# A change to a kernel

A Trainium2 kernel in raw Bass. Each change is traced through the code before it is run; then its result is given, and at the end why.

## The inputs

The reference program's inputs, by name, type and shape:

~~~text
x: float32 [8, 128, 128]
ctx_1024: float32 [8, 77, 128]
mask_1x1xSxS2_bk1: bool [1, 1, 128, 77]
L0_attn_ln_gamma: float32 [128]
L0_attn_ln_beta: float32 [128]
L0_attn_w_qkv: float32 [128, 384]
L0_attn_b_qkv: float32 [384]
L0_attn_w_out: float32 [128, 128]
L0_attn_b_out: float32 [128]
L0_xattn_Wq: float32 [128, 128]
L0_xattn_Wkv: float32 [128, 256]
L0_xattn_Wp: float32 [128, 128]
L0_xattn_bp: float32 [128]
L0_xattn_ln_g: float32 [8]
L0_xattn_ln_b: float32 [8]
L0_ffn_gate_w: float32 [8, 128]
L0_ffn_down_w: float32 [8, 64, 128]
L0_ffn_down_b: float32 [8, 64]
L0_ffn_up_w: float32 [8, 128, 64]
L0_ffn_up_b: float32 [8, 128]
L1_attn_ln_w: float32 [128]
L1_attn_ln_b: float32 [128]
L1_attn_r_w1: float32 [128, 64]
L1_attn_r_b1: float32 [64]
L1_attn_r_w2: float32 [64, 1]
L1_attn_r_b2: float32 [1]
L1_attn_Wq: float32 [128, 128]
L1_attn_bq: float32 [128]
L1_attn_Wk: float32 [128, 128]
L1_attn_bk: float32 [128]
L1_attn_Wv: float32 [128, 128]
L1_attn_bv: float32 [128]
L1_attn_Wo: float32 [128, 128]
L1_attn_bo: float32 [128]
L1_attn_in_w: float32 [128, 512]
L1_attn_conv_w: float32 [256, 4]
L1_attn_conv_b: float32 [256]
L1_attn_xproj_w: float32 [256, 40]
L1_attn_dt_w: float32 [8, 256]
L1_attn_dt_b: float32 [256]
L1_attn_A_log: float32 [256, 16]
L1_attn_Dp: float32 [256]
L1_attn_out_w: float32 [256, 128]
L1_xattn_W_q: float32 [128, 128]
L1_xattn_W_k: float32 [128, 128]
L1_xattn_W_v: float32 [128, 128]
L1_xattn_W_o: float32 [128, 128]
L1_ffn_gate_w: float32 [128, 8]
L1_ffn_Wg: float32 [8, 128, 256]
L1_ffn_Wu: float32 [8, 128, 256]
L1_ffn_Wd: float32 [8, 256, 128]
~~~

## The kernel

This version passes the check below. Parts that the changes do not touch are left out, as marked.

~~~python
from contextlib import ExitStack
import math
import numpy as np
import concourse.bass as bass
from concourse import mybir
F32 = mybir.dt.float32
BF16 = mybir.dt.bfloat16
U8 = mybir.dt.uint8
ALU = mybir.AluOpType
ACT = mybir.ActivationFunctionType
AX = mybir.AxisListType
B, T, D = 8, 128, 128
H, HD = 16, 8
G = 4
J = H // G
NU = B * G
NC = 77
VW = 32
HB = B // 2
E0, BN = 8, 64
KSEL = T // 4
TS = T - KSEL
DC, DS, DTR = 4, 16, 8
DIN = 2 * D
NH = DIN // 128
# ... lines 26 to 30 left out
class Ring:
    def __init__(self, banks, full, copied, jobs):
        self.banks, self.full, self.copied, self.jobs = banks, full, copied, jobs
        self.index = {name: n for n, name in enumerate(jobs)}
        self.filled = self.emptied = 0
    def fill(self, pe, name):
        n, size = self.filled, len(self.banks)
        assert self.jobs[n] == name, (self.jobs[n], name)
        if n >= size:
            pe.wait_ge(self.copied, n - size + 1)
        self.filled += 1
        return self.banks[n % size]
    def take(self, reader, name):
        n = self.emptied
        assert self.jobs[n] == name, (self.jobs[n], name)
        reader.wait_ge(self.full, n + 1)
        self.emptied += 1
        return self.banks[n % len(self.banks)]
    def wait_copied(self, eng, *names):
        eng.wait_ge(self.copied, max(self.index[n] for n in names) + 1)
    def drain(self, pe):
        if self.filled:
            pe.wait_ge(self.copied, self.filled)
# ... lines 54 to 62 left out
class Attention:
    def __init__(self, sem, name, nk, scale, kM, V, Wo, XB, Xout, masked=False):
        self.nk, self.scale, self.kM, self.V = nk, scale, kM, V
# ... lines 66 to 94 left out
ACT_JOBS = (["ctxT.0", "ctxT.1", "x0T.0", "x0T.1", "q1.0", "k1.0", "q1.1", "k1.1"]
            + ["x1T.0", "down3T", "up3T", "gate3T", "x1T.1", "k2.0", "k2.1", "q2T.0", "q2T.1"]
            + ["x2T.0"] + [f"hid.{t}.{c}" for c in range(2) for t in range(4)]
            + ["xnT.0", "xnT.1", "router.0", "router.1", "srow.0", "srow.1", "W5T", "xprojT", "Wdt.0", "Wdt.1", "k5.0", "k5.1", "v5.0", "v5.1", "xpT.0", "xpT.1"]
            + ["qa", "ka", "permT.0", "permT.1"] + [f"conv.{h}.{c}" for h in range(2) for c in range(2)]
            + [f"delta.{h}.{c}" for h in range(2) for c in range(2)] + [f"z.{h}.{c}" for h in range(2) for c in range(2)]
# ... lines 101 to 107 stand in the diff
        _build(nc, ctx, a, out)
def _build(nc, ctx, a, out):
    def sb(name, shape, dt=F32):
        return ctx.enter_context(nc.sbuf_tensor(name, shape, dt))
    def sem(name):
        return ctx.enter_context(nc.semaphore(name))
    PS = ctx.enter_context(nc.psum_tensor("PS", [128, 8, 512], F32))
    ident = sb("ident", [128, 128])
    identb = sb("identb", [128, 128], BF16)
    before = sb("before", [128, 128])
    after = sb("after", [128, 128])
    colnum = sb("colnum", [128, 128])
# ... lines 120 to 128 stand in the diff
    table_out = sb("table_out", [128, 8])
    gamma1 = sb("gamma1", [128, 1]); beta1 = sb("beta1", [128, 1])
    Wqkv1 = sb("Wqkv1", [128, 3 * D]); bqk1 = sb("bqk1", [128, 2]); bv1 = sb("bv1", [128, D])
    Wo1 = sb("Wo1", [128, D]); bo1 = sb("bo1", [128, D])
    Wq2 = sb("Wq2", [128, D]); Wkv2 = sb("Wkv2", [128, 2 * D]); Wp2 = sb("Wp2", [128, D]); bp2 = sb("bp2", [128, D])
# ... lines 134 to 152 left out
    inw4 = sb("inw4", [128, 2 * DIN]); convw = sb("convw", [128, DIN, DC]); convb = sb("convb", [128, NH])
    convin = sb("convin", [128, DC, DIN])
    xprojT = sb("xprojT", [DTR, NH, 128])
    Wdt = sb("Wdt", [128, NH, DIN])
    xproj = sb("xproj", [128, NH, DTR + 2 * DS]); dtw = sb("dtw", [DTR, DIN]); dtb = sb("dtb", [128, NH])
    Alog = sb("Alog", [128, NH, DS]); Aneg = sb("Aneg", [128, NH, DS]); Dp = sb("Dp", [128, NH])
    outw4 = sb("outw4", [128, NH, D])
    gate6 = sb("gate6", [128, E1])
    X = [sb(f"X{i}", [128, B, D]) for i in range(2)]
    XH = sb("XH", [128, B, D])
    XB = sb("XB", [128, B, D])
    xT = sb("xT", [128, B, T])
    ctxT = sb("ctxT", [128, B, NC])
    qT = sb("qT", [128, B, T])
    big = sb("big", [128, J * B * T + B * H * VW])
    kM1 = big[:, 0:J * B * T].rearrange("p (j b t) -> p j b t", j=J, b=B)
    V1 = big[:, J * B * T:].rearrange("p (b h w) -> p b h w", b=B, h=H)
    kM2 = sb("kM2", [128, J, B, NC]); V2full = sb("V2", [128, B * H * VW]); V2 = V2full[0:NC].rearrange("p (b h w) -> p b h w", b=B, h=H)
    kM5 = sb("kM5", [128, J, B, NC]); V5 = sb("V5", [NC, B, H, VW])
    mb1 = sb("mb1", [128, J]); sc2 = sb("sc2", [128, J]); sh2 = sb("sh2", [128, J]); mb4 = sb("mb4", [128, J])
    qc = sb("qc", [128, B, D]); sq = sb("sq", [128, B, D])
# ... lines 174 to 176 left out
    att = sb("att", [128, 2 * H * T])
    PT = att[:].rearrange("p (i g j t) -> p i g j t", i=2, g=G, j=J)
    mxp = sb("mxp", [128, 3, G, 32]); negsel = sb("negsel", [128, J, T], BF16); selc = sb("selc", [128, J])
# ... lines 180 to 188 left out
    dring = Ring([4, 5, 6, 7], sem("dve_bank_full"), sem("dve_bank_copied"), DVE_JOBS)
# ... lines 190 to 192 left out
    def event(name):
        if name not in ev:
            ev[name] = sem(name)
        return ev[name]
# ... lines 197 to 211 left out
    loads = {
# ... lines 213 to 236 left out
        "bc4": [(posbias[TS:T, :], row(a["L1_attn_bo"], KSEL))],
        "ssm": [(inw4[:], a["L1_attn_in_w"]),
                (convw[:], a["L1_attn_conv_w"].rearrange("(o n) c -> o n c", o=1).to_broadcast([128, DIN, DC])),
                (convb[:], a["L1_attn_conv_b"].rearrange("(h p) -> p h", p=128)),
                (xproj[:], a["L1_attn_xproj_w"].rearrange("(h p) n -> p h n", p=128)),
# ... lines 242 to 255 left out
    W768 = B * TS
    du = untransposed[:].rearrange("p (h n) -> p h n", h=NH)
    xc = V2full[:, 0:NH * W768].rearrange("p (h n) -> p h n", h=NH)
    zs = V2full[:, NH * W768:2 * NH * W768].rearrange("p (h n) -> p h n", h=NH)
    delta = big[:, 0:2 * W768].rearrange("p (h n) -> p h n", h=NH)
    def spare(t):
        return t[:].rearrange("p b d -> p (b d)")[:, 0:W768]
# ... lines 263 to 276 stand in the diff
    sp_relu = big[:, 8 * W768:10 * W768].rearrange("p (h n) -> p h n", h=NH)
    PADT = DC - 1 + T
    xpT = sb("xpT", [128, B, PADT])
    hrT = big[0:D // 2, 2 * B * T:3 * B * T].rearrange("p (b t) -> p b t", b=B)
    Srow = big[:, 0:B * T].rearrange("p (b t) -> p b t", b=B)
    scol = sb("scol", [128, B]); gt = big[:, B * T:2 * B * T].rearrange("p (b t) -> p b t", b=B); eq = V2full[:, 2 * NH * W768:2 * NH * W768 + B * T].rearrange("p (b t) -> p b t", b=B)
    rank = sb("rank", [128, B]); ties = sb("ties", [128, B]); sel = sb("sel", [128, B]); unsel = sb("unsel", [128, B]); cumU = sb("cumU", [128, B])
    pos = sb("pos", [128, B]); posa = sb("posa", [128, B])
    Perm = gt; PermT = eq
    qTa = ctxT[:].rearrange("p b t -> p (b t)")[:, 0:B * KSEL].rearrange("p (b k) -> p b k", b=B); kMa = att[:, 1536:1536 + J * B * KSEL].rearrange("p (j b k) -> p j b k", j=J, b=B); va = R[:, 0:2, :]
    Pa = convw[:].rearrange("p n c -> p (n c)").rearrange("p (n k) -> p n k", k=KSEL)
    PaT = XB[:].rearrange("p b d -> p (b d)").rearrange("p (n k) -> p n k", k=KSEL)
    mxa = sb("mxa", [128, 2 * H]); sma = sb("sma", [128, 2 * H])
# ... lines 290 to 299 stand in the diff
    g8 = sb("g8", [8, 8]); m8 = sb("m8", [8, 1]); c8 = sb("c8", [8, 8]); t64 = sb("t64", [8, 8, 8]); e64 = sb("e64", [8, 8, 8])
    r8 = sb("r8", [8, 8]); cT = sb("cT", [128, 8]); cexp = sb("cexp", [128, 4, B])
    aff = sb("aff", [128, B, E1]); am = sb("am", [128, B])
    hidE = [big[:, i * NI * B * T:(i + 1) * NI * B * T].rearrange("p (i n) -> p i n", i=NI) for i in range(2)]
    Wg6 = V2full[:, 0:E1 * IW].rearrange("p (e n) -> p e n", e=E1)
    Wu6 = V2full[:, E1 * IW:2 * E1 * IW].rearrange("p (e n) -> p e n", e=E1)
    Wd6 = big[:, 2 * NI * B * T:2 * NI * B * T + E1 * NI * D].rearrange("p (e n) -> p e n", e=E1 * NI)
    silu6 = [kM2flat[:, i * 512:(i + 1) * 512] for i in range(4)]
    block = ctx.enter_context(nc.Block())
    @block.sync
    def _(sp):
# ... lines 311 to 316 stand in the diff
        sp.dma_start(Wd6, a["L1_ffn_Wd"].rearrange("e (i p) d -> p (e i) d", p=128)).then_inc(experts_loaded, 16)
        for c in range(2):
            sp.wait_ge(event("out_ready"), c + 1)
            sp.dma_start(out.rearrange("b t d -> t b d")[:, c * HB:(c + 1) * HB, :],
                         X[0][:, c * HB:(c + 1) * HB, :]).then_inc(stored, 16)
        sp.wait_ge(stored, 32)
    @block.gpsimd
    def _(pool):
        P_ = nc.gpsimd
        def step(ins):
            pool.wait_ge(pool_step.sem, pool_step.then(ins))
        def affine(t, op, pattern, multiplier=1):
            return P_.affine_select(out=t, in_=t, compare_op=op, fill=1.0, base=0, pattern=pattern,
                                    channel_multiplier=multiplier)
        P_.memset(ident[:], 0.0)
        P_.memset(neg_half[:], -0.5)
        P_.memset(half_bh[:], -0.5)
        P_.memset(upb3[:], 0.0).then_inc(event("upb_zero"), 1)
        step(P_.memset(eps_col[:], EPS))
        affine(ident[:], ALU.not_equal, [[-1, 128]]).then_inc(const_ready, 1)
        pool.wait_ge(const_ready, 1)
# ... lines 338 to 344 stand in the diff
        affine(identb[:], ALU.not_equal, [[-1, 128]])
        affine(before[:], ALU.is_ge, [[1, 128]], -1)
        affine(after[:], ALU.is_ge, [[-1, 128]])
        affine(earlier[:], ALU.is_ge, [[-1, 8], [1, 8]], 0)
        def value_ones(*values):
            for v in values:
                ins = P_.memset(v[:, :, :, HD:VW], 0.0)
            step(ins)
            for v in values:
                ins = P_.memset(v[:, :, :, HD:HD + 1], 1.0)
            ins.then_inc(event("v_ones"), 1)
        powers = Count(ln_rstd)
        def rstds():
            for c in range(2):
                pool.wait_ge(ln_var, powers.n + 1)
                h = slice(c * HB, (c + 1) * HB)
                powers.then(P_.tensor_tensor(out=rstd[:, h], in0=ve[:, h], in1=neg_half[:], op=ALU.pow))
        def attention_pool(at, later=None):
            for b in range(B):
                pool.wait_ge(at.eps_ready, b + 1)
                P_.tensor_tensor(out=rstd[:, b:b + 1], in0=ve[:, b:b + 1], in1=neg_half[:, 0:1], op=ALU.pow)\
# ... lines 366 to 368 left out
        def wide(bias):
            return bias[:].rearrange("p (o n) -> p o n", o=1).to_broadcast([128, B, D])
        rstds()
        P_.iota(colnum[:], pattern=[[1, 128]], base=0, channel_multiplier=0, allow_small_or_imprecise_dtypes=True)
        P_.iota(slot_base[:], pattern=[[0, 1]], base=TS, channel_multiplier=1, allow_small_or_imprecise_dtypes=True)
        P_.memset(xpT[:, :, 0:DC - 1], 0.0)
# ... lines 375 to 382 stand in the diff
            dring.wait_copied(pool, "kv.3")
            P_.tensor_tensor(out=sq[0:NC], in0=qc[0:NC], in1=qc[0:NC], op=ALU.mult).then_inc(event("k_sq"), 1)
        k_parts = iter(K_PARTS)
        def key_rstds():
# ... lines 387 to 390 left out
            P_.tensor_tensor(out=hr1[0:NC, n], in0=hvar[0:NC, n], in1=half_bh[0:NC, 0:n.stop - n.start], op=ALU.pow)\
                .then_inc(event("k_rstd"), 1)
        def residual1():
            loaded(pool, "x0", "x1", "a1")
            step(P_.tensor_tensor(out=XB[:], in0=X[0][:], in1=X[0][:], op=ALU.add))
            P_.tensor_tensor(out=XB[:], in0=XB[:], in1=wide(bo1), op=ALU.add).then_inc(at1.xb_ready, 1)
        def residual2():
            loaded(pool, "l2")
            P_.tensor_tensor(out=XB[:], in0=X[1][:], in1=wide(bp2), op=ALU.add).then_inc(at2.xb_ready, 1)
# ... lines 400 to 405 left out
        pool.wait_ge(aring.full, aring.index["k2.1"] + 1)
        P_.tensor_tensor(out=sq[:, 0:HB], in0=qc[:, 0:HB], in1=qc[:, 0:HB], op=ALU.mult).then_inc(event("q_sq"), 1)
        pool.wait_ge(at1.x_ready, B)
        residual2()
# ... lines 410 to 418 stand in the diff
            pool.wait_ge(event("ve4_ready"), c + 1)
            P_.tensor_tensor(out=rstd4[:, h], in0=ve4[:, h], in1=neg_half[:], op=ALU.pow).then_inc(event("rstd4_ready"), 1)
        for c in range(2):
            h = slice(c * HB, (c + 1) * HB)
            P_.tensor_tensor(out=rstd[:, h], in0=ve[:, h], in1=neg_half[:], op=ALU.pow).then_inc(event("rstd3_ready"), 1)
        pool.wait_ge(event("equal_scores"), 1)
        P_.tensor_tensor(out=eq, in0=eq, in1=before[:].rearrange("p (o t) -> p o t", o=1).to_broadcast([128, B, T]),
# ... lines 426 to 429 left out
        P_.tensor_tensor(out=qGa, in0=qTa.rearrange("p (o b) k -> p o b k", o=1).to_broadcast([128, G, B, KSEL]),
                         in1=groupmask[:].rearrange("p (g o q) -> p g o q", o=1, q=1).to_broadcast([128, G, B, KSEL]),
                         op=ALU.mult).then_inc(event("qa_copies"), 1)
        aring.wait_copied(pool, "conv.1.1")
        for h in range(NH):
            P_.tensor_scalar(out=xD[:, h * W768:(h + 1) * W768], in0=xc[:, h, :], scalar1=Dp[:, h:h + 1], scalar2=None,
# ... lines 436 to 446 stand in the diff
        rstds()
    @block.scalar
    def _(act):
        A_ = nc.scalar.activation
        def step(ins):
            act.wait_ge(act_step.sem, act_step.then(ins))
        def copy_out(name, dst, view, func=ACT.Identity, **kw):
            A_(dst, view(aring.take(act, name)), func, **kw).then_inc(aring.copied, 1)
        def masked(name, dst, view, scale, shift):
            i = aring.take(act, name)
            for j in range(J):
                ins = A_(dst(j), view(i), ACT.Identity, scale=scale[:, j:j + 1],
                         **({"bias": shift[:, j:j + 1]} if shift is not None else {}))
            ins.then_inc(aring.copied, 1)
# ... lines 461 to 466 left out
        def attention_scalar(at, between):
            nk = at.nk
            for i in range(-2, B + 4):
                if 0 <= i - 1 < B:
# ... lines 471 to 473 left out
                    A_(outT[:], bank4(6), ACT.Copy).then_inc(at.outT_copied, 1)
                if -1 <= i < B + 2:
                    lo, hi = (0 if i + 1 < B else T), (2 * T if i >= 2 else T)
                    act.wait_ge(at.flipped_ready, i + 2)
                    A_(flipped[:, i % 2, lo:hi], PS[:, 7, lo:hi], ACT.Copy).then_inc(at.flipped_copied, 1)
                if 0 <= i < B:
                    if i >= 2:
                        act.wait_ge(at.pv_done, i - 1)
                    for g in range(G):
                        act.wait_ge(at.shifted_ready, G * i + g + 1)
                        A_(PT[0:nk, i % 2, g], bank4(at.bank(("exp", i), g), nk), ACT.Exp, scale=at.scale)\
# ... lines 485 to 488 left out
        def table(func):
            k = next(tables)
            A_(table_out[:, k:k + 1], eps_col[:], func)
# ... lines 492 to 517 left out
        A_(hr0[:], hss[:], ACT.Sqrt, scale=1.0 / HD, bias=eps_col[:]).then_inc(event("q_std"), 1)
# ... lines 519 to 524 left out
        A_(g8[:], g8[:], ACT.Exp).then_inc(event("gate3_exp"), 1)
# ... lines 526 to 535 left out
        copy_out("xprojT", xprojT[:], lambda i: PS[0:DTR, i, 0:NH * 128].rearrange("p (h n) -> p h n", h=NH))
        for h in range(NH):
            copy_out(f"Wdt.{h}", Wdt[:, h, :], lambda i: PS[:, i, 0:DIN])
# ... lines 539 to 543 left out
        for c in range(2):
            copy_out(f"xpT.{c}", xpT[:, c * HB:(c + 1) * HB, DC - 1:], bank4, scale=lnwb4[:, 0:1], bias=lnwb4[:, 1:2])
# ... lines 546 to 551 left out
        W384 = HB * TS
        def conv_silu(h, c):
            copy_out(f"conv.{h}.{c}", xc[:, h, c * W384:(c + 1) * W384], lambda i: PS[:, i, 0:W384], ACT.Silu,
# ... lines 555 to 557 left out
        A_(Pa, Pa, ACT.Exp, scale=1 / math.sqrt(HD)).then_inc(event("pa_exp"), 1)
        loaded(act, "ssm")
        A_(Aneg[:], Alog[:], ACT.Exp).then_inc(event("a_exp"), 1)
# ... lines 561 to 563 left out
        for h in range(NH):
            for c in range(2):
                i = aring.take(act, f"delta.{h}.{c}")
                w = slice(c * W384, (c + 1) * W384)
                A_(sp_abs[:, h, w], PS[:, i, 0:W384], ACT.Abs, bias=dtb[:, h:h + 1])
                A_(sp_relu[:, h, w], PS[:, i, 0:W384], ACT.Relu, bias=dtb[:, h:h + 1]).then_inc(aring.copied, 1)
            act.wait_ge(aring.copied, aring.emptied)
            A_(sp_exp[:, h, :], sp_abs[:, h, :], ACT.Exp, scale=-1.0).then_inc(event("sp_exp"), 1)
        for h in range(NH):
            act.wait_ge(event("sp_exp"), h + 1)
            A_(sp_log[:, h, :], sp_exp[:, h, :], ACT.Ln, bias=1.0).then_inc(event("sp_log"), 1)
        table(ACT.Exp)
        for h in range(NH):
            for c in range(2):
                copy_out(f"z.{h}.{c}", zs[:, h, c * W384:(c + 1) * W384], lambda i: PS[:, i, 0:W384], ACT.Copy)
        def decay(n):
            s, h = n // NH, n % NH
            if n < NH:
                act.wait_ge(event("delta_ready"), n + 1)
            if n >= NDA:
                act.wait_ge(event("h_ready"), n - NDA + 1)
# ... lines 585 to 602 stand in the diff
        for c in range(2):
            copy_out(f"q5.{c}", half(qT, c), bank4)
        attention_scalar(at5, {B: lambda: copy_out("x5T.0", half(xT, 0), bank4)})
        for k in range(E1 * NI * 2):
            if k == NI * 2:
                dring.wait_copied(act, "logits6")
                A_(aff[:], aff[:], ACT.Exp).then_inc(event("aff_exp"), 1)
# ... lines 610 to 612 left out
            A_(silu6[k % 4], PS[:, k % 2, :], ACT.Silu).then_inc(event("silu_ready"), 1)
    @block.vector
    def _(dve):
        V_ = nc.vector
        def step(ins):
            dve.wait_ge(dve_step.sem, dve_step.then(ins))
        def take(name):
            return dring.take(dve, name)
# ... lines 621 to 633 left out
        def norm_apply(src, dst, done, c):
            norm_apply.taken += 1
            dve.wait_ge(ln_rstd, norm_apply.taken)
            for b in range(c * HB, (c + 1) * HB):
                ins = V_.tensor_scalar(dst[:, b, :], src[:, b, :], mv[:, b, 0:1], rstd[:, b:b + 1],
                                       ALU.subtract, ALU.mult)
            ins.then_inc(event(done), 1)
        norm_apply.taken = 0
        def centre(W, k):
            w = W.rearrange("p (h d) -> p h d", h=H)
            step(V_.tensor_reduce(wmean[:, k, :], w, axis=AX.X, op=ALU.add))
            step(V_.tensor_scalar(wmean[:, k, :], wmean[:, k, :], 1.0 / HD, None, ALU.mult))
            return V_.tensor_tensor(w, w, wmean[:, k, :].rearrange("p (h o) -> p h o", o=1).to_broadcast([128, H, HD]),
                                    ALU.subtract)
        def head_sums(rows, squares, sums):
            dve.wait_ge(event(squares), 1)
            V_.tensor_reduce(hss[0:rows], sq[0:rows].rearrange("p b (h d) -> p (b h) d", d=HD), axis=AX.X,
# ... lines 651 to 659 left out
        def attention_vector(at, between):
            nk = at.nk
            def maximum(b, g):
# ... lines 663 to 665 left out
                V_.tensor_reduce(mxp[:, b % 3, g, 0:J],
                                 PS[:, at.bank(("max", b), g), 0:J * nk].rearrange("p (j k) -> p j k", j=J),
                                 axis=AX.X, op=ALU.max).then_inc(at.max_ready, 1)
            def remainder(b, k):
# ... lines 670 to 674 left out
                V_.tensor_tensor(mxp[:, b % 3, :, J * (k + 1):J * (k + 2)], whole, upper(mxp)[:, b % 3, :, J * k:J * (k + 1)],
                                 ALU.subtract).then_inc(at.part_ready, 1)
            o = PS[:, 6, :].rearrange("p (h w) -> p h w", h=H)
            for i in range(-2, B + 4):
# ... lines 679 to 719 left out
                if left:
                    dve.wait_ge(at.rstd_ready, b + 1)
                    V_.tensor_scalar(at.Xout[:, b, :], R[:, b, :], mv[:, b, 0:1], rstd[:, b:b + 1],
                                     ALU.subtract, ALU.mult).then_inc(at.x_ready, 1)
# ... lines 724 to 752 left out
        for p in range(4):
            kv = PS[0:NC, take(f"kv.{p}"), :].rearrange("p (b n) -> p b n", b=2)
            V_.tensor_copy(qc[0:NC, 2 * p:2 * p + 2, :], kv[:, :, 0:D])
            V_.tensor_copy(V2[:, 2 * p:2 * p + 2, :, 0:HD], kv[:, :, D:2 * D].rearrange("p b (h d) -> p b h d", h=H))\
                .then_inc(dring.copied, 1)
        for c in range(2):
            i = take(f"v1.{c}")
            V_.tensor_tensor(V1[:, c * HB:(c + 1) * HB, :, 0:HD],
                             bank4(i).rearrange("p b (h d) -> p b h d", h=H),
                             bv1[:].rearrange("p (o h d) -> p o h d", o=1, h=H).to_broadcast([128, HB, H, HD]),
                             ALU.add).then_inc(dring.copied, 1)
# ... lines 764 to 783 left out
        for c in range(2):
            V_.tensor_copy(half(qc, c), bank4(take(f"q2.{c}"))).then_inc(dring.copied, 1)
        dring.wait_copied(dve, "q2.1")
        dve.wait_ge(aring.full, aring.index["k2.1"] + 1)
# ... lines 788 to 797 left out
        for c in range(2):
            if c:
                V_.tensor_copy(half(xT, 1), bank4(take("x2T.1"))).then_inc(dring.copied, 1)
                dve.wait_ge(dring.copied, dring.emptied)
# ... lines 802 to 807 left out
        V_.tensor_scalar(g8[:], PS[0:8, i, 0:8], m8[:], 1.0 / T, ALU.subtract, ALU.mult).then_inc(dring.copied, 1)
# ... lines 809 to 825 left out
        V_.tensor_copy(cT[0:E0], PS[0:8, take("cT"), 0:8]).then_inc(dring.copied, 1)
        V_.tensor_copy(cexp[:], PS[:, take("cexp"), 0:4 * B].rearrange("p (t b) -> p t b", t=4)).then_inc(dring.copied, 1)
        dve.wait_ge(dring.copied, dring.emptied)
# ... lines 829 to 834 left out
        for c in range(2):
            h = slice(c * HB, (c + 1) * HB)
            V_.tensor_tensor(half(R, c), half(X[0], c), bank4(take(f"up.{c}")), ALU.add).then_inc(dring.copied, 1)
            dve.wait_ge(dring.copied, dring.emptied)
# ... lines 839 to 846 left out
        for c in range(2):
            dve.wait_ge(event("rstd4_ready"), c + 1)
            for b in range(c * HB, (c + 1) * HB):
                ins = V_.tensor_scalar(XH[:, b, :], R[:, b, :], mv[:, b, 0:1], rstd4[:, b:b + 1], ALU.subtract, ALU.mult)
            ins.then_inc(event("xh4"), 1)
        for c in range(2):
            dve.wait_ge(event("rstd3_ready"), c + 1)
            for b in range(c * HB, (c + 1) * HB):
                V_.tensor_scalar(X[1][:, b, :], R[:, b, :], mv[:, b, 0:1], rstd[:, b:b + 1], ALU.subtract, ALU.mult)
        aring.wait_copied(dve, "srow.1")
        V_.tensor_copy(scol[:], PS[:, take("scol"), 0:B]).then_inc(dring.copied, 1)
        dve.wait_ge(dring.copied, dring.emptied)
        V_.tensor_tensor(eq, Srow, wide(scol[:], [128, B, T]), ALU.is_equal).then_inc(event("equal_scores"), 1)
        step(V_.tensor_tensor(gt, Srow, wide(scol[:], [128, B, T]), ALU.is_gt))
        step(V_.tensor_reduce(rank[:], gt, axis=AX.X, op=ALU.add))
        dve.wait_ge(event("equal_earlier"), 1)
        step(V_.tensor_reduce(ties[:], eq, axis=AX.X, op=ALU.add))
# ... lines 864 to 866 left out
        i = take("cumU")
        V_.tensor_copy(cumU[:], PS[:, i, 0:B])
        V_.tensor_scalar(posa[:], PS[:, i, 0:B], -2.0, slot_base[:], ALU.mult, ALU.add).then_inc(dring.copied, 1)
        dve.wait_ge(dring.copied, dring.emptied)
        step(V_.tensor_tensor(posa[:], posa[:], sel[:], ALU.mult))
        step(V_.tensor_tensor(pos[:], cumU[:], posa[:], ALU.add))
        V_.tensor_tensor(Perm, colnum[:].rearrange("p (o t) -> p o t", o=1).to_broadcast([128, B, T]),
# ... lines 874 to 876 left out
        V_.tensor_tensor(va, PS[:, take("va"), 0:256].rearrange("p (b n) -> p b n", b=2),
                         bv4[:].rearrange("p (o n) -> p o n", o=1).to_broadcast([128, 2, D]), ALU.add)\
            .then_inc(dring.copied, 1)
        dve.wait_ge(event("sa_ready"), 1)
        Sa = PS[:, 4:8, 0:256].rearrange("p g (n k) -> p g n k", k=KSEL)
        step(V_.tensor_reduce(mxa[:].rearrange("p (g n) -> p g n", g=G), Sa, axis=AX.X, op=ALU.max))
        for g in range(G):
            ins = V_.tensor_tensor(Pa[:, 8 * g:8 * g + 8, :], Sa[:, g], wide(mxa[:, 8 * g:8 * g + 8], [128, 8, KSEL]),
                                   ALU.subtract)
        ins.then_inc(event("pa_shifted"), 1)
        dve.wait_ge(event("pa_exp"), 1)
        step(V_.tensor_reduce(sma[:], Pa, axis=AX.X, op=ALU.add))
        step(V_.reciprocal(sma[:], sma[:]))
# ... lines 890 to 904 stand in the diff
            dve.wait_ge(event("sp_exp"), h + 1)
            step(V_.tensor_scalar(sp_abs[:, h, :], sp_exp[:, h, :], 1.0, -1.0, ALU.add, ALU.add))
            step(V_.tensor_tensor(sp_abs[:, h, :], sp_exp[:, h, :], sp_abs[:, h, :], ALU.subtract))
            step(V_.tensor_tensor(sp_relu[:, h, :], sp_abs[:, h, :], sp_relu[:, h, :], ALU.add))
            if h == 0:
                dve.wait_ge(event("oa_ready"), 1)
                for n in range(2):
                    ins = V_.tensor_tensor(oa_heads[:, 16 * n:16 * n + 16, :].rearrange("p (c j) q -> p c j q", c=4),
                                           PS[:, 4:8, n * 128:(n + 1) * 128].rearrange("p c (j q) -> p c j q", j=J),
                                           headmask[:].rearrange("p (a j b) -> p a j b", a=1, b=1).to_broadcast([128, 4, J, KSEL]),
                                           ALU.mult)
                ins.then_inc(event("oa_masked"), 1)
# ... lines 917 to 921 left out
        for h in range(NH):
            dve.wait_ge(event("delta_ready"), h + 1)
            V_.tensor_tensor(du[:, h, :], delta[:, h, :], xc[:, h, :], ALU.mult).then_inc(event("du_ready"), 1)
        def scan(m):
            dve.wait_ge(event("dBu_ready"), m + 1)
            dve.wait_ge(event("dA_ready"), m + 1)
            if m >= NHS:
# ... lines 929 to 954 stand in the diff
            n = slice(512 * k, 512 * k + 512)
            dve.wait_ge(event("hC_used"), NH * (DS - 1) + (1 if k == 0 else NH))
            V_.tensor_tensor(xc_flat[:, n], PSflat[:, n], zs_flat[:, n], ALU.mult).then_inc(event("y_gated"), 1)
        loaded(dve, "bc4")
        for c in range(2):
            V_.tensor_tensor(dpos[TS:T, c * HB:(c + 1) * HB, :],
                             PS[TS:T, take(f"dposA.{c}"), :].rearrange("p (b n) -> p b n", b=HB),
                             posbias[TS:T, :].rearrange("p (o n) -> p o n", o=1).to_broadcast([KSEL, HB, D]),
                             ALU.add).then_inc(dring.copied, 1)
        for c in range(2):
            V_.tensor_copy(dpos[0:TS, c * HB:(c + 1) * HB, :],
                           PS[0:TS, take(f"dposS.{c}"), :].rearrange("p (b n) -> p b n", b=HB)).then_inc(dring.copied, 1)
        for c in range(2):
            i = take(f"dl.{c}")
            V_.scalar_tensor_tensor(half(R, c), half(X[1], c), 2.0, bank4(i), ALU.mult, ALU.add).then_inc(dring.copied, 1)
            dve.wait_ge(dring.copied, dring.emptied)
# ... lines 971 to 975 left out
        V_.tensor_copy(half(xT, 1), bank4(take("x5T.1"))).then_inc(dring.copied, 1)
        dve.wait_ge(at5.x_ready, B)
        for e in range(E1 + 1):
# ... lines 979 to 988 left out
            if e == 0:
                i = take("logits6")
                lg = PS[:, i, 0:B * E1].rearrange("p (b e) -> p b e", b=B)
                step(V_.tensor_reduce(am[:], lg, axis=AX.X, op=ALU.max))
                V_.tensor_tensor(aff[:], lg, wide(am[:], [128, B, E1]), ALU.subtract).then_inc(dring.copied, 1)
                dve.wait_ge(dring.copied, dring.emptied)
                dve.wait_ge(event("aff_exp"), 1)
                step(V_.tensor_reduce(am[:], aff[:], axis=AX.X, op=ALU.add))
# ... lines 997 to 1015 left out
    def _(pe):
        M_ = nc.tensor.matmul
        def fill(ring, name):
            return ring.fill(pe, name)
# ... lines 1020 to 1023 left out
        def transposes(name, srcs, rows, cols, ring=aring):
# ... lines 1025 to 1027 left out
            ins.then_inc(ring.full, 1)
        def product(ring, name, lhsT, rhs, rows=128, cols=512):
            i = fill(ring, name)
            M_(PS[0:rows, i, 0:cols], lhsT, rhs, start=True, stop=True).then_inc(ring.full, 1)
        def row_products(ring, name, lhsTs, rhs, rows=128, width=D):
# ... lines 1033 to 1035 left out
            ins.then_inc(ring.full, 1)
        def transposed_half(stage, c, X_, ready, per_half, ring=aring):
            pe.wait_ge(ready, per_half * (c + 1))
# ... lines 1039 to 1042 left out
        def attention_tensor(at, between):
            nk = at.nk
            aring.drain(pe)
            dring.drain(pe)
# ... lines 1047 to 1171 left out
        nc.tensor.transpose(PS[0:8, i, 0:8], c8[:], ident[0:8, 0:8]).then_inc(dring.full, 1)
# ... lines 1173 to 1176 left out
        ins.then_inc(dring.full, 1)
        hidden(1, (2, 3))
        for c in range(2):
# ... lines 1180 to 1187 left out
            ins.then_inc(dring.full, 1)
# ... lines 1189 to 1200 left out
        ins.then_inc(dring.full, 1)
# ... lines 1202 to 1205 left out
        for h in range(NH):
            ins = nc.tensor.transpose(PS[0:DTR, i, h * 128:(h + 1) * 128], xproj[:, h, 0:DTR], ident[:])
        ins.then_inc(aring.full, 1)
        aring.wait_copied(pe, "xprojT")
        for h in range(NH):
            product(aring, f"Wdt.{h}", xprojT[:, h, :], dtw[:], cols=DIN)
# ... lines 1212 to 1215 left out
        product(dring, "cumU", after[:], unsel[:], cols=B)
# ... lines 1217 to 1219 left out
        for c in range(2):
            i = fill(aring, f"xpT.{c}")
            for b4 in range(HB):
                ins = M_(PS[:, i, b4 * T:(b4 + 1) * T], XH[:, c * HB + b4, :], Perm[:, c * HB + b4, :], start=True, stop=True)
            ins.then_inc(aring.full, 1)
# ... lines 1225 to 1227 left out
        W384 = HB * TS
        chosen = xpT[:, :, DC - 1 + TS:]
        product(aring, "qa", Wqkvo4[:, 0, :], chosen, cols=B * KSEL)
        product(aring, "ka", Wqkvo4[:, 1, :], chosen, cols=B * KSEL)
        i = fill(dring, "va")
        for b in range(B):
            n, c = b // 4, b % 4
            ins = M_(PS[32 * c:32 * c + 32, i, n * D:(n + 1) * D], chosen[:, b, :], Wqkvo4[:, 2, :], start=True, stop=True)
        ins.then_inc(dring.full, 1)
        for c in range(2):
            transposes(f"permT.{c}", [Perm[:, b, :] for b in range(c * HB, (c + 1) * HB)], 128, 128)
        def conv(h, c):
            i = fill(aring, f"conv.{h}.{c}")
            for j in range(DC):
                ins = M_(PS[:, i, 0:W384], convin[:, j, 128 * h:128 * h + 128],
                         xpT[:, c * HB:(c + 1) * HB, j:j + TS], start=(j == 0), stop=(j == DC - 1))
            ins.then_inc(aring.full, 1)
        conv(0, 0)
        dring.drain(pe)
        aring.wait_copied(pe, "ka")
        pe.wait_ge(event("qa_copies"), 1)
        for g in range(G):
            for b in range(B):
                n, c = b // 4, b % 4
                ins = M_(PS[32 * c:32 * c + 32, 4 + g, n * 128:(n + 1) * 128].rearrange("p (j k) -> p j k", j=J),
                         qGa[:, g, b, :], kMa[:, :, b, :], start=True, stop=True)
        ins.then_inc(event("sa_ready"), 1)
        conv(0, 1)
        for c in range(2):
# ... lines 1257 to 1267 stand in the diff
                i = fill(aring, f"delta.{h}.{c}")
                for k in range(NH):
                    ins = M_(PS[:, i, 0:W384], Wdt[:, k, 128 * h:128 * h + 128], xc[:, k, c * W384:(c + 1) * W384],
                             start=(k == 0), stop=(k == NH - 1))
                ins.then_inc(aring.full, 1)
        pe.wait_ge(event("paT"), 1)
        dring.drain(pe)
        for n in range(2):
            for c in range(4):
                r = slice(32 * c, 32 * c + 32)
                for g in range(G):
                    ins = M_(PS[32 * g:32 * g + 32, 4 + c, n * 128:(n + 1) * 128].rearrange("p (j q) -> p j q", j=J),
                             va[r, n, 32 * g:32 * g + 32], PaT[r, 8 * g + 4 * n:8 * g + 4 * n + 4, :], start=True, stop=True)
        ins.then_inc(event("oa_ready"), 1)
        for h in range(NH):
            for c in range(2):
# ... lines 1284 to 1310 stand in the diff
                pe.wait_ge(event("last_hC_ready"), 1)
# ... lines 1312 to 1332 stand in the diff
            i = fill(dring, f"dposA.{c}")
            for b4 in range(HB):
                ins = M_(PS[TS:T, i, b4 * D:(b4 + 1) * D], oaT[:, c, 32 * b4:32 * b4 + 32], Wqkvo4[:, 3, :],
                         start=True, stop=True)
            ins.then_inc(dring.full, 1)
        pe.wait_ge(event("y_gated"), 3)
        for c in range(2):
            i = fill(dring, f"dposS.{c}")
            for b4 in range(HB):
                b = c * HB + b4
                for h in range(NH):
                    ins = M_(PS[0:TS, i, b4 * D:(b4 + 1) * D], xc[:, h, b * TS:(b + 1) * TS], outw4[:, h, :],
                             start=(h == 0), stop=(h == NH - 1))
            ins.then_inc(dring.full, 1)
        for c in range(2):
            dring.wait_copied(pe, f"dposS.{c}")
            i = fill(dring, f"dl.{c}")
            for b4 in range(HB):
                b = c * HB + b4
                ins = M_(PS[:, i, b4 * D:(b4 + 1) * D], PermT[:, b, :], dpos[:, b, :], start=True, stop=True)
            ins.then_inc(dring.full, 1)
        x_transposed("x4T", X[0], event("x4"), 1)
        for c in range(2):
            aring.wait_copied(pe, f"x4T.{c}")
            product(aring, f"q5.{c}", W5T[:, 0, :], half(xT, c))
        def gate_up(e, c):
            for i in range(NI):
# ... lines 1360 to 1362 left out
                M_(PS[:, n % 2, :], Wg6[:, e, i * 128:(i + 1) * 128], half(xT, c), start=True, stop=True)\
# ... lines 1364 to 1366 left out
                M_(PS[:, 2 + n % 2, :], Wu6[:, e, i * 128:(i + 1) * 128], half(xT, c), start=True, stop=True)\
                    .then_inc(event("up_ready"), 1)
        def first_expert():
            pe.wait_ge(experts_loaded, 3 * 16)
            aring.drain(pe)
            gate_up(0, 0)
        pe.wait_ge(event("v_ones"), 3)
        attention_tensor(at5, {B: lambda: transposed_half("x5T", 0, X[1], at5.x_ready, HB), B + 2: first_expert})
        loaded(pe, "g6")
        transposed_half("x5T", 1, X[1], at5.x_ready, HB, dring)
        dring.wait_copied(pe, "x5T.1")
        gate_up(0, 1)
        row_products(dring, "logits6", [xT[:, b, :] for b in range(B)], gate6[:], width=E1)
# ... lines 1380 to 1390 left out
        for e in range(1, E1):
            for c in range(2):
                gate_up(e, c)
            if e == 1:
                dring.drain(pe)
# ... lines 1396 to 1422 left out
~~~

## The check

Each version is built for the chip and then run in the instruction-level simulator with its race detector on. The run must end, and the outputs must be finite and agree with the reference within bounds. A version can fail by a data race, a semaphore race, a deadlock, NaN or inf, wrong values, a read of memory that it has not written, or a refusal by the build. The simulator fills memory that was never written with NaN and refuses most reads of bytes that still belong to an earlier tile. The race detector takes semaphore waits and drains, with what follows from them, as order. Queue order serves between TensorE's matmuls and transposes, except in the row-tile case below; on another engine it does not order a compute instruction's write after an earlier compute instruction's read, whatever the distance. It also counts as data races, when nothing orders them, two engines on one PSUM bank and 32-partition quadrant, reads included; two matmuls from different row tiles of one tiling mode into one bank and quadrant; and two Pool instructions in which different Q7 cores both read or both write the same 16 partitions, the cores being counted from each operand's start partition. A wait on an engine's compute instruction covers its earlier compute instructions. Most reads of SBUF or PSUM bytes last written under another tensor's name are refused, padding included.

## Change 1, to the kernel above

~~~diff
--- before.py
+++ after.py
@@ -101,7 +101,7 @@
             + ["x4T.0", "x4T.1", "q5.0", "q5.1", "x5T.0"])
 DVE_JOBS = (["kv.0", "kv.1", "kv.2", "kv.3", "v1.0", "v1.1", "q2.0", "q2.1"]
             + ["x2T.1", "logits8", "cT", "cexp", "up.0", "up.1", "scol"]
-            + ["cumU", "va", "BC.0", "BC.1", "dposA.0", "dposA.1", "dposS.0", "dposS.1", "dl.0", "dl.1", "x5T.1", "logits6"])
+            + ["cumU", "va", "BT", "C.0", "C.1", "dposA.0", "dposA.1", "dposS.0", "dposS.1", "dl.0", "dl.1", "x5T.1", "logits6"])
 def build(nc, a, out):
     ctx = ExitStack()
     with ctx:
@@ -120,9 +120,8 @@
     slot_base = sb("slot_base", [128, 1])
     groupmask = sb("groupmask", [128, G])
     headmask = sb("headmask", [128, J])
-    part_pick = sb("part_pick", [96, 32], BF16)
     spread8 = sb("spread8", [E0, E0 * BN])
-    xprojBC = sb("xprojBC", [128, NH, 3 * 2 * DS])
+    BT = sb("BT", [128, NH * B * TS // 256, DS])
     earlier = sb("earlier", [8, 8, 8])
     neg_half = sb("neg_half", [128, HB])
     eps_col = sb("eps_col", [128, 1])
@@ -263,14 +262,19 @@
     dA = [big[:, (2 + i) * W768:(3 + i) * W768] for i in range(2)] + [spare(X[0])]
     PSflat = PS[:].rearrange("p k n -> p (k n)")
     ypieces = [(0, 0, 512), (0, 512, 768), (1, 0, 256), (1, 256, 768)]
-    SPREAD = 3
-    dBu = [PSflat[:, 5 * 512 + i * W768:5 * 512 + (i + 1) * W768] for i in range(2)]
+    dBu = [PSflat[:, (4 + 2 * i) * 512:(4 + 2 * i) * 512 + W768] for i in range(2)]
+    NK = W768 // 128
+    duT = big[:, 4 * W768:6 * W768].rearrange("p (k d) -> p k d", k=NK)
+    qTflat = qT[:].rearrange("p b t -> p (b t)")
+    scaled = [[att[:, 1536 + 256 * k:1536 + 256 * (k + 1)] for k in range(NK)],
+              [qTflat[:, 256 * k:256 * (k + 1)] for k in range(4)] + [att[:, 3072 + 256 * k:3072 + 256 * (k + 1)] for k in range(2)]]
     hst = [big[:, (6 + i) * W768:(7 + i) * W768] for i in range(2)] + [spare(sq)]
     hC = [big[:, (8 + i) * W768:(9 + i) * W768] for i in range(2)] + [spare(XB), spare(ctxN)]
     NDA, NDB, NHS, NHC = len(dA), len(dBu), len(hst), len(hC)
     kM2flat = kM2[:].rearrange("p j b n -> p (j b n)")
     xD = kM2flat[:, 0:2 * W768]
-    Csb = [kM2flat[:, 2 * W768:3 * W768], spare(XH)]
+    Csb = [kM2flat[:, 2 * W768:3 * W768], spare(XH), spare(xT)]
+    NCS = len(Csb)
     sp_abs = big[:, 2 * W768:4 * W768].rearrange("p (h n) -> p h n", h=NH)
     sp_exp = big[:, 4 * W768:6 * W768].rearrange("p (h n) -> p h n", h=NH)
     sp_log = big[:, 6 * W768:8 * W768].rearrange("p (h n) -> p h n", h=NH)
@@ -290,10 +294,7 @@
     oaT = R[:, 4:6, :]
     oa_heads = Pa
     qGa = att[:, 3072:4096].rearrange("p (g b k) -> p g b k", g=G, b=B)
-    Ebflat = att[0:96, 0:1536]
-    sqb = sq[0:96].rearrange("p b d -> p (b d)").bitcast(BF16)
-    BC, BC3 = Ebflat[:, 0:W768], Ebflat[:, W768:].bitcast(BF16)[:, 0:W768]
-    BCh, BCm = sqb[:, 0:W768], sqb[:, W768:2 * W768]
+    Crows = att[0:DS, 0:W768]
     dpos = qc
     hid = big[:, 0:4 * B * T].rearrange("p (t n) -> p t n", t=4)
     pooledT = sb("pooledT", [128, B])
@@ -311,6 +312,11 @@
         load(sp, "x0", "ln1", "a1")
         sp.wait_ge(event("upb_zero"), 1)
         load(sp, "l2", "l3", "l4", "l5", "ssm", "bc4", "g6")
+        dring.wait_copied(sp, "C.1")
+        for s in range(DS):
+            if s >= NCS:
+                sp.wait_ge(event("hC_ready"), NH * (s - NCS + 1))
+            sp.dma_start(Csb[s % NCS], Crows[s:s + 1, :].to_broadcast([128, W768])).then_inc(event("c_copied"), 16)
         sp.wait_ge(dring.full, dring.index["dl.1"] + 1)
         sp.dma_start(Wg6, a["L1_ffn_Wg"].rearrange("e d n -> d e n")).then_inc(experts_loaded, 16)
         sp.dma_start(Wu6, a["L1_ffn_Wu"].rearrange("e d n -> d e n")).then_inc(experts_loaded, 16)
@@ -338,7 +344,6 @@
         P_.memset(identb[:], 0.0)
         P_.memset(before[:], 0.0)
         P_.memset(after[:], 0.0)
-        P_.memset(part_pick[:], 0.0)
         P_.memset(earlier[:], 0.0)
         P_.memset(mxp[:], 0.0).then_inc(event("mxp_zero"), 1)
         step(P_.memset(spread8[:], 1.0))
@@ -375,8 +380,6 @@
         P_.memset(cT[:], 0.0)
         P_.tensor_tensor(out=spread8[:].rearrange("p (e c) -> p e c", e=E0), in0=spread8[:].rearrange("p (e c) -> p e c", e=E0),
                          in1=ident[0:E0, 0:E0].rearrange("p (e o) -> p e o", o=1).to_broadcast([E0, E0, BN]), op=ALU.mult)
-        for k in range(3):
-            step(affine(part_pick[32 * k:32 * k + 32, :], ALU.not_equal, [[-1, 32]]))
         value_ones(V1)
         value_ones(V2)
         def key_squares():
@@ -410,9 +413,7 @@
         attention_pool(at2)
         loaded(pool, "ssm")
         for j in range(DC):
-            P_.tensor_tensor(out=convin[:, j, :], in0=inw4[:, 0:DIN], in1=convw[:, :, j], op=ALU.mult)
-        for k in range(3):
-            ins = P_.tensor_copy(xprojBC[:, :, 2 * DS * k:2 * DS * (k + 1)], xproj[:, :, DTR:])
+            ins = P_.tensor_tensor(out=convin[:, j, :], in0=inw4[:, 0:DIN], in1=convw[:, :, j], op=ALU.mult)
         ins.then_inc(event("ssm_weights"), 1)
         for c in range(2):
             h = slice(c * HB, (c + 1) * HB)
@@ -436,11 +437,11 @@
                              op0=ALU.mult).then_inc(event("xD_ready"), 1)
         for n in range(NH * DS - 1):
             s = n // NH
-            pool.wait_ge(event("c_copied"), s + 1)
+            pool.wait_ge(event("c_copied"), 16 * (s + 1))
             pool.wait_ge(event("h_ready"), n + 1)
             if n >= NHC:
                 pool.wait_ge(event("hC_used"), n - NHC + 1)
-            P_.tensor_tensor(out=hC[n % NHC], in0=hst[n % NHS], in1=Csb[s % 2], op=ALU.mult)\
+            P_.tensor_tensor(out=hC[n % NHC], in0=hst[n % NHS], in1=Csb[s % NCS], op=ALU.mult)\
                 .then_inc(event("hC_ready"), 1)
         rstds()
         attention_pool(at5)
@@ -585,18 +586,31 @@
             A_(dA[n % NDA].rearrange("p (b t) -> p b t", b=B)[:, :, 1:TS],
                delta[:, h, :].rearrange("p (b t) -> p b t", b=B)[:, :, 1:TS],
                ACT.Exp, scale=Aneg[:, h, s:s + 1]).then_inc(event("dA_ready"), 1)
-        for h in range(NH):
-            decay(h)
+        def scale(s):
+            if s == 0:
+                dring.wait_copied(act, "BT")
+                act.wait_ge(event("duT0_copied"), 1)
+                act.wait_ge(event("duT1_copied"), 1)
+            if s >= 2:
+                act.wait_ge(event("dBu_ready"), NH * (s - 1))
+            for k in range(NK):
+                ins = A_(scaled[s % 2][k], duT[:, k, :], ACT.Identity, scale=BT[:, k, s:s + 1])
+            ins.then_inc(event("scaled"), 1)
+        decay(0)
+        act.wait_ge(event("duT_ready"), 1)
+        A_(duT[:, :, 0:128], PSflat[:, 4 * 512:4 * 512 + W768].rearrange("p (k d) -> p k d", k=NK), ACT.Identity)\
+            .then_inc(event("duT0_copied"), 1)
+        decay(1)
+        scale(0)
+        decay(2)
+        scale(1)
         for s in range(DS):
-            if s + 1 < DS:
-                decay(NH * (s + 1))
-            act.wait_ge(event("c_ready"), s + 1)
-            if s >= 2:
-                act.wait_ge(event("hC_ready"), NH * (s - 1))
-            A_(Csb[s % 2].rearrange("p (c n) -> p c n", c=2), PS[:, SPREAD:SPREAD + 2, 0:W384], ACT.Copy)\
-                .then_inc(event("c_copied"), 1)
-            if s + 1 < DS:
-                decay(NH * (s + 1) + 1)
+            if NH * s + 3 < NH * DS:
+                decay(NH * s + 3)
+            if s + 2 < DS:
+                scale(s + 2)
+            if NH * s + 4 < NH * DS:
+                decay(NH * s + 4)
         A_(zs[:], zs[:], ACT.Silu).then_inc(event("z_ready"), 1)
         for c in range(2):
             copy_out(f"x4T.{c}", half(xT, c), bank4)
@@ -890,15 +904,9 @@
         step(V_.tensor_tensor(Pa, Pa, wide(sma[:], [128, 2 * H, KSEL]), ALU.mult))
         V_.transpose(PaT.rearrange("p n k -> p (n k)"), Pa.rearrange("p n k -> p (n k)")).then_inc(event("paT"), 1)
         W384 = HB * TS
-        for c in range(2):
-            V_.tensor_copy(BC[:, c * W384:(c + 1) * W384], PS[0:96, take(f"BC.{c}"), 0:W384]).then_inc(dring.copied, 1)
-        dve.wait_ge(dring.copied, dring.emptied)
-        step(V_.tensor_copy(BCh, BC))
-        V_.tensor_copy(BC3[0:32], BCh[0:32])
-        step(V_.tensor_tensor(BC, BC, BCh, ALU.subtract))
-        step(V_.tensor_copy(BCm, BC))
-        V_.tensor_copy(BC3[32:64], BCm[32:64])
-        V_.tensor_tensor(BC3[64:96], BC[64:96], BCm[64:96], ALU.subtract).then_inc(event("bc_parts"), 1)
+        V_.tensor_copy(BT[:].rearrange("p k s -> p (k s)"), PS[:, take("BT"), 0:NK * DS]).then_inc(dring.copied, 1)
+        for c in range(2):
+            V_.tensor_copy(Crows[:, c * W384:(c + 1) * W384], PS[0:DS, take(f"C.{c}"), 0:W384]).then_inc(dring.copied, 1)
         dve.wait_ge(event("a_exp"), 1)
         V_.tensor_scalar(Aneg[:], Aneg[:], -1.0, None, ALU.mult)
         for h in range(NH):
@@ -929,26 +937,21 @@
                 dve.wait_ge(event("hC_ready"), m - NHS + 1)
             V_.tensor_tensor_scan(hst[m % NHS], dA[m % NDA], dBu[m % NDB], 0.0, ALU.mult, ALU.add)\
                 .then_inc(event("h_ready"), 1)
-        for s in range(DS):
-            dve.wait_ge(event("b_ready"), s + 1)
-            for h in range(NH):
-                n = NH * s + h
-                if s == 0:
-                    dve.wait_ge(event("du_ready"), h + 1)
-                if n >= NDB:
-                    dve.wait_ge(event("h_ready"), n - NDB + 1)
-                V_.tensor_tensor(dBu[n % NDB].rearrange("p (c n) -> p c n", c=2),
-                                 du[:, h, :].rearrange("p (c n) -> p c n", c=2),
-                                 PS[:, SPREAD:SPREAD + 2, 0:W384], ALU.mult).then_inc(event("dBu_ready"), 1)
-            for h in range(NH):
-                scan(NH * s + h)
+        dve.wait_ge(event("duT_ready"), 2)
+        V_.tensor_copy(duT[:, :, 128:256], PSflat[:, 6 * 512:6 * 512 + W768].rearrange("p (k d) -> p k d", k=NK))\
+            .then_inc(event("duT1_copied"), 1)
+        for n in range(NH * DS):
+            scan(n)
+            if n == 8:
+                dve.wait_ge(event("oa_masked"), 1)
+                V_.tensor_reduce(oaT.rearrange("p n (c q) -> p (n c) q", c=4),
+                                 oa_heads.rearrange("p (b j) q -> p b q j", j=J), axis=AX.X,
+                                 op=ALU.add).then_inc(event("oaT_ready"), 1)
         n = NH * DS - 1
-        dve.wait_ge(event("c_copied"), DS)
+        dve.wait_ge(event("c_copied"), 16 * DS)
         dve.wait_ge(event("h_ready"), n + 1)
         dve.wait_ge(event("hC_used"), n - NHC + 1)
-        V_.tensor_tensor(hC[n % NHC], hst[n % NHS], Csb[(DS - 1) % 2], ALU.mult).then_inc(event("last_hC_ready"), 1)
-        V_.tensor_reduce(oaT.rearrange("p n (c q) -> p (n c) q", c=4), oa_heads.rearrange("p (b j) q -> p b q j", j=J),
-                         axis=AX.X, op=ALU.add).then_inc(event("oaT_ready"), 1)
+        V_.tensor_tensor(hC[n % NHC], hst[n % NHS], Csb[(DS - 1) % NCS], ALU.mult).then_inc(event("last_hC_ready"), 1)
         dve.wait_ge(event("z_ready"), 1)
         xc_flat, zs_flat = (t.rearrange("p h n -> p (h n)") for t in (xc, zs))
         for k in range(3):
@@ -1257,11 +1260,17 @@
             conv(1, c)
         aring.wait_copied(pe, "conv.1.1")
         pe.wait_ge(event("pa_shifted"), 1)
+        i = fill(dring, "BT")
+        for k in range(NK):
+            for h in range(NH):
+                ins = M_(PS[:, i, k * DS:(k + 1) * DS], xc[:, h, k * 128:(k + 1) * 128], xproj[:, h, DTR:DTR + DS],
+                         start=(h == 0), stop=(h == NH - 1))
+        ins.then_inc(dring.full, 1)
         for c in range(2):
             w = slice(c * W384, (c + 1) * W384)
-            i = fill(dring, f"BC.{c}")
+            i = fill(dring, f"C.{c}")
             for h in range(NH):
-                ins = M_(PS[0:96, i, 0:W384], xprojBC[:, h, :], xc[:, h, w], start=(h == 0), stop=(h == NH - 1))
+                ins = M_(PS[0:DS, i, 0:W384], xproj[:, h, DTR + DS:], xc[:, h, w], start=(h == 0), stop=(h == NH - 1))
             ins.then_inc(dring.full, 1)
         for h in range(NH):
             for c in range(2):
@@ -1284,27 +1293,23 @@
                 product(aring, f"z.{h}.{c}", inw4[:, DIN + 128 * h:DIN + 128 * h + 128],
                         xpT[:, c * HB:(c + 1) * HB, DC - 1:DC - 1 + TS], cols=W384)
         pe.wait_ge(event("oa_masked"), 1)
-        pe.wait_ge(event("bc_parts"), 1)
         def y_piece(h, lo, hi):
             return PSflat[:, h * W768 + lo:h * W768 + hi]
         def y_start():
             pe.wait_ge(event("xD_ready"), NH)
             for k in range(3):
                 M_(PS[:, k, :], ident[:], xD[:, k * 512:(k + 1) * 512], start=True, stop=False)
-        def spread_B(s):
-            if s:
-                pe.wait_ge(event("c_copied"), s)
-            spread(DS * 0 + s, "b_ready")
-        def spread_C(s):
-            pe.wait_ge(event("dBu_ready"), NH * (s + 1))
-            spread(DS * 1 + s, "c_ready")
-        def spread(r, ready):
-            for c in range(2):
-                ins = M_(PS[:, SPREAD + c, 0:W384], part_pick[:, r:r + 1].to_broadcast([96, 128]),
-                         BC3[:, c * W384:(c + 1) * W384], start=True, stop=True)
-            ins.then_inc(event(ready), 1)
-        def accumulate(s, h):
-            n = NH * s + h
+        def inputs(n):
+            s, h = n // NH, n % NH
+            pe.wait_ge(event("scaled"), s + 1)
+            if n >= NDB:
+                pe.wait_ge(event("h_ready"), n - NDB + 1)
+            for k in range(NK):
+                ins = nc.tensor.transpose(dBu[n % NDB][:, 128 * k:128 * (k + 1)],
+                                          scaled[s % 2][k][:, 128 * h:128 * (h + 1)], ident[:])
+            ins.then_inc(event("dBu_ready"), 1)
+        def accumulate(n):
+            h = n % NH
             if n < NH * DS - 1:
                 pe.wait_ge(event("hC_ready"), n + 1)
             else:
@@ -1312,21 +1317,26 @@
             for k, lo, hi in ypieces:
                 if k == h:
                     ins = M_(y_piece(h, lo, hi), ident[:], hC[n % NHC][:, lo:hi], start=False,
-                             stop=(s == DS - 1 and (h, lo) != (0, 512)))
+                             stop=(n // NH == DS - 1 and (h, lo) != (0, 512)))
             ins.then_inc(event("hC_used"), 1)
         aring.drain(pe)
-        for s in range(DS):
-            spread_B(s)
-            if s == 0:
-                y_start()
-            else:
-                accumulate(s - 1, 0)
-            spread_C(s)
-            if s:
-                accumulate(s - 1, 1)
+        dring.drain(pe)
         for h in range(NH):
-            accumulate(DS - 1, h)
-        pe.wait_ge(event("c_copied"), DS)
+            pe.wait_ge(event("du_ready"), h + 1)
+            for k in range(NK):
+                ins = nc.tensor.transpose(PSflat[:, (4 + 2 * h) * 512 + 128 * k:(4 + 2 * h) * 512 + 128 * (k + 1)],
+                                          du[:, h, 128 * k:128 * (k + 1)], ident[:])
+            ins.then_inc(event("duT_ready"), 1)
+        y_start()
+        pe.wait_ge(event("duT0_copied"), 1)
+        inputs(0)
+        pe.wait_ge(event("duT1_copied"), 1)
+        for n in range(1, NH * DS):
+            inputs(n)
+            if n >= 3:
+                accumulate(n - 3)
+        for n in range(NH * DS - 3, NH * DS):
+            accumulate(n)
         pe.wait_ge(event("h_ready"), NH * DS)
         pe.wait_ge(event("oaT_ready"), 1)
         for c in range(2):
~~~

### Trace

1. Hunks in order.
- DVE_JOBS: BC.0 and BC.1 become BT, C.0 and C.1, so later ring banks shift by one.
- Tensors: part_pick and xprojBC go; BT is [128, 6, 16].
- Views: dBu in banks 4-5 and 6-7; duT in big[3072:4608]; scaled in att and qT; Csb has three slots (kM2flat, XH, xT); Crows is att[0:16, 0:768].
- SP: 16 broadcast DMAs into Csb, each adding 16 to c_copied.
- Pool: part_pick and xprojBC work removed; c_copied waits become 16*(s+1).
- ACT: scale(s) and the duT half 0 copy are added, the Csb copies removed.
- DVE: BT and C copies, duT half 1 copy, plain scan loop, oaT reduce moved to n == 8.
- PE: BT and C products, du transposes, inputs(n), accumulate(n-3).

2. Ring counts. Eight jobs, then seven, put cumU at 15 and va at 16. BT is 17 (bank 5), C.0 18 (bank 6), C.1 19 (bank 7), dposA.0 20 (bank 4), dposA.1 21 (bank 5), dposS 6 and 7, dl 4 and 5, x5T.1 bank 6, logits6 bank 7. The fills follow that order on PE and the takes follow it on DVE. Could BT meet the Sa reads in banks 4-7? `pe.wait_ge(event("pa_shifted"), 1)` precedes the fill. The oa products come after `dring.drain(pe)`.

3. BT product. W768 = 8*96 = 768 and NK = 6. Each k writes 16 columns over h = 0, 1, start on h = 0. A later start clears the bank's written bits, not its data, and each earlier group is already complete. The values survive. Rows are positions, so BT[:, k, s:s+1] is the correct per-position scale, and the second transpose restores channel rows.

4. duT against sp_exp: both are big[3072:4608]. ACT copies half 0 after duT_ready 1. PE reached that after du_ready 1, which DVE gives after its loop that reads both halves of sp_exp. The ACT Ln reads should be covered through sp_log before delta; those delta lines are left out, so no fault is printed. DVE's half 1 copy waits for duT_ready 2.

5. PSUM in the recurrence. du transposes for h=0 use banks 4-5, for h=1 banks 6-7. ACT may read 4-5 while PE writes 6-7: different banks. inputs(0) waits duT0_copied; inputs(1) waits duT1_copied. inputs(2) waits h_ready 1, inputs(16) h_ready 15, inputs(31) h_ready 30, each the scan that last read that pair. y stays in banks 0-2. The scan takes one PSUM input, dBu, with dA in SBUF. dposA.0 now enters bank 4, after `pe.wait_ge(event("h_ready"), NH * DS)`.

6. scaled slots. scale(2) waits dBu_ready 2, scale(15) waits dBu_ready 28; these cover both transposes from s-2. Slot 0 covers old kMa columns and slot 1 old qGa columns plus qT; PE's reads of kMa and qGa precede duT_ready in its order. Sizes: att[3072:3584], and qT columns 0:1024, fit.

7. Is there a waiting cycle? ACT issues decay 0, 1, scale 0, decay 2, scale 1, then decay 3, scale 2, decay 4. decay(3) wants h_ready 1, which needs dA 0 and scaled 1, both earlier. For s=7, decay(17) wants h_ready 15 and scale(9) wants dBu_ready 16; inputs(15) needs h_ready 14. accumulate(n-3) wants hC_ready n-2, and Pool then needs hC_used n-6 at most. The last trips end with accumulate 29, 30, 31. At n == 8 DVE waits on oa_masked, its own earlier signal. No cycle appears.

8. Removed Pool steps. The part_pick instructions were the only ones there starting at partitions 32 and 64. value_ones still has its own step between the overlapping memsets, and spread8 was waited before its multiply. In the ssm loop `ins` is now assigned by the tensor_tensor, so the increment remains.

9. Csb reuse. DMA 3 waits hC_ready 2 (products 0 and 1 done with slot 0), DMA 8 waits 12, DMA 15 waits 26. Those counts free the right slot, provided hC_ready really implies that the slot's data had landed. XH's xpT reads are earlier on PE than C.1, and DVE's copy of C.1 is waited. The source repeats one partition through a step of 0; the Trainium skill's DMA page allows a repeated source.

10. Do the c_copied counts identify one DMA? SP issues s = 0, 1, 2 with no wait between them: `if s >= NCS: sp.wait_ge(...)` skips all three. All use `.then_inc(event("c_copied"), 16)`. Pool waits `16 * (s + 1)`, so n = 0 waits for 16. The skill's DMA page states that each participating engine posts +1 on its own, and that with two DMAs in flight on one semaphore a multiple of 16 can be filled by the later one. Completion is also not FIFO per issuing engine. With 48 increments outstanding, 16 can be reached by parts of DMA 0, 1 and 2.

11. Does another line order them? hC_ready first gates DMA 3, itself derived from the doubtful waits. In the middle, DMA 8 needs hC_ready 12, while DMAs 6 and 7 may still be outstanding, and Pool's wait for 112 can be met by either. Only DVE's final `16 * DS` = 256 is a total needing every increment. By contrast, the printed `stored` and `experts_loaded` waits ask for totals of 32 and 48. Nothing closes the suspicion.

12. Weighing. PSUM slots, duT, scaled and the wait graph trace clean on the printed lines. The fault is the intermediate c_copied threshold with up to three DMAs sharing one semaphore, present from Pool's first wait on every schedule. The stale Csb read would follow from it, but the ambiguous wait comes first. A semaphore race is expected; the remaining doubt is whether the detector takes DMAs of one queue as ordered.

Verdict before the run: it fails with a semaphore race (chance of passing: 20 in 100).

### Result

The version was refused by the build.

~~~text
ValueError: Cannot broadcast partition dimension for SBTensorHandle or PSumTensorHandle
  line 1431, in kernel: build(nc, args, out)
  line 108, in build: _build(nc, ctx, a, out)
  line 310, in _build: @block.sync
  line 319, in _: sp.dma_start(Csb[s % NCS], Crows[s:s + 1, :].to_broadcast([128, W768])).then_inc(event("c_copied"), 16)
~~~

## Trying a fix

The message refuses line 319, the SP call whose source is `Crows[s:s + 1, :].to_broadcast([128, W768])`. `Crows` is `att[0:DS, 0:W768]`, an SBUF view, so its row is one partition and the call asks for a broadcast of the partition dimension. The build forbids that; step 9 took the repeated source as allowed. A repair has to give each broadcast a DRAM source, as the `convw` load has, so the 16 rows are stored once to a DRAM scratch tensor and that store is awaited. Behind it stands the fault of step 10: DMAs 0, 1 and 2 are issued without a wait between them and share `c_copied`, so their increments are not ordered after those that the wait for 16 counts. One semaphore per `Csb` slot cures it, with the waits on Pool and DVE recounted.

~~~diff
--- before.py
+++ after.py
@@ -296,4 +296,5 @@
     qGa = att[:, 3072:4096].rearrange("p (g b k) -> p g b k", g=G, b=B)
     Crows = att[0:DS, 0:W768]
+    Cdram = nc.dram_tensor("Cdram", [DS, W768], F32, kind="Internal")
     dpos = qc
     hid = big[:, 0:4 * B * T].rearrange("p (t n) -> p t n", t=4)
@@ -314,8 +315,10 @@
         load(sp, "l2", "l3", "l4", "l5", "ssm", "bc4", "g6")
         dring.wait_copied(sp, "C.1")
+        sp.dma_start(Cdram[:, :], Crows).then_inc(event("c_stored"), 16)
+        sp.wait_ge(event("c_stored"), 16)
         for s in range(DS):
             if s >= NCS:
                 sp.wait_ge(event("hC_ready"), NH * (s - NCS + 1))
-            sp.dma_start(Csb[s % NCS], Crows[s:s + 1, :].to_broadcast([128, W768])).then_inc(event("c_copied"), 16)
+            sp.dma_start(Csb[s % NCS], Cdram[s:s + 1, :].to_broadcast([128, W768])).then_inc(event(f"c_copied{s % NCS}"), 16)
         sp.wait_ge(dring.full, dring.index["dl.1"] + 1)
         sp.dma_start(Wg6, a["L1_ffn_Wg"].rearrange("e d n -> d e n")).then_inc(experts_loaded, 16)
@@ -438,5 +441,5 @@
         for n in range(NH * DS - 1):
             s = n // NH
-            pool.wait_ge(event("c_copied"), 16 * (s + 1))
+            pool.wait_ge(event(f"c_copied{s % NCS}"), 16 * (s // NCS + 1))
             pool.wait_ge(event("h_ready"), n + 1)
             if n >= NHC:
@@ -949,5 +952,5 @@
                                  op=ALU.add).then_inc(event("oaT_ready"), 1)
         n = NH * DS - 1
-        dve.wait_ge(event("c_copied"), 16 * DS)
+        dve.wait_ge(event(f"c_copied{(DS - 1) % NCS}"), 16 * ((DS - 1) // NCS + 1))
         dve.wait_ge(event("h_ready"), n + 1)
         dve.wait_ge(event("hC_used"), n - NHC + 1)
~~~

The broadcast now reads DRAM, after a wait for the full count of the store. On one slot, DMA s + 3 is issued after `hC_ready` reaches 2(s + 1), behind both Pool waits for DMA s, so no count mixes two transfers. DVE waits for 96 on slot 0, the total of its six DMAs. The risks are the declaration of the scratch tensor, three more semaphores, and faults in the recurrence or in left-out lines that the build stop hid. Chance of passing: 70 in 100.

The patched version passed the check.

The run confirms that the build accepts a DRAM source whose leading axis is widened, and that the check finds no race with one semaphore per `Csb` slot; it was not run on a chip. No run tested the semaphore hunks alone. A DRAM source is not the only possible repair, as the try says: the kernel before the change carried each row to all partitions with a matmul. The patch cures the refusal for the check. It gives up broadcasting straight from SBUF: the first load now waits for a store to DRAM. The three-slot prefetch stays.

## Why change 1 failed

The deciding rule comes from the message: an on-chip view cannot be widened along its partition axis, here the first axis of the [1, 768] slice. No schedule, wait or count is involved in the refusal.

Before the change, `part_pick[:, r:r + 1].to_broadcast([96, 128])` widened a free axis, and a matmul carried the row to all partitions through PSUM.

The second rule, which no run tested alone, concerns counting: for DMAs on one semaphore, an increment that a wait did not count is safe only when ordered after that wait or after the increments it counted. Before the change ACT's copies raised `c_copied` by one each, in order; DMAs in flight together have no such order.

On a chip. The build refuses this version, so no program exists and nothing reaches a chip.

The trace in hindsight. Step 9 went wrong. It reads "The source repeats one partition through a step of 0; the Trainium skill's DMA page allows a repeated source." It saw the exact operand and took permission to repeat data for permission to form that view of SBUF. Comparing it with the other printed `to_broadcast` calls would have raised the doubt: among them a leading axis is widened to 128 only in the `convw` load, whose source is DRAM, and no other printed SBUF or PSUM view has its partition axis widened. The exact refusal is known only from the message.

Steps 10 and 11 rest on a sound reading of the DMA page: three DMAs can be outstanding on `c_copied`, and a wait for 16 does not identify the first. A semaphore race there is likely, but no run tried it, and it ranks after a build refusal, which step 12 did not weigh. The patched version does not have it, because each slot increments its own `c_copied{s % NCS}`. One sentence of step 11 is false: DVE's final wait is not the only one for the total, since Pool's wait at n = 30, where s = 15, also asks for 16 * 16 = 256. The earlier Pool waits stay ambiguous, so the suspicion is not changed.

Step 8's claim that the `part_pick` instructions were the only ones there starting at partitions 32 and 64 was not shown, as some Pool lines are left out.

To carry over. When a change adds `to_broadcast` on an SBUF or PSUM view, check which axis grows: widening the partition axis is refused by the builder, while a DRAM source may have its leading axis widened to 128. Settle whether each new operand can be built before ranking races.
